# A change to a kernel

A Trainium2 kernel in raw Bass. Each change is traced through the code before it is run; then its result is given, and at the end why.

## The inputs

From the reference program:

~~~python
kernel_name = 'mk_gnn_preln_d1_gnn_r8_00ccca'
_drawn_inputs = setup_inputs
def setup_inputs(seed: int=0):
    np.random.seed(seed)
    _w = jnp.asarray
    def _rec_inputs():
        import jax
        import jax.numpy as jnp
        _gk = jax.random.key(seed)
        x = -0.0003713 + 1 * jax.random.normal(jax.random.fold_in(_gk, 1), (6250, 256), jnp.float32)
        _s = jax.random.randint(jax.random.fold_in(_gk, 2), (50000,), 0, 6250, jnp.int32)
        _d = jax.random.randint(jax.random.fold_in(_gk, 3), (50000,), 0, 6250, jnp.int32)
        _loop = jnp.arange(6250, dtype=jnp.int32)
        src = jnp.concatenate([_s, _d, _loop])
        dst = jnp.concatenate([_d, _s, _loop])
        _o = jnp.argsort(dst, stable=True)
        src = src[_o]
        dst = dst[_o]
        edge_attr_64 = -9.77346e-05 + 0.999888 * jax.random.normal(jax.random.fold_in(_gk, 12), (106250, 64), jnp.float32)
        return (x, src, dst, edge_attr_64)
    x, src, dst, edge_attr_64 = _rec_inputs()
    def _L0_gnn_setup():
        import jax, jax.numpy as jnp
        import numpy as np
        ALPHA = 0.2
        key = jax.random.key(seed)
        ks = jax.random.split(key, 6)
        N, E, F_IN, F_OUT, E_DIM = (6250, 100000, 256, 256, 64)
        h = jax.random.normal(ks[0], (N, F_IN), dtype=jnp.float32)
        e_feat = jax.random.normal(ks[1], (E, E_DIM), dtype=jnp.float32)
        W = jax.random.normal(ks[2], (F_OUT, F_IN), dtype=jnp.float32) * (1.0 / np.sqrt(F_IN))
        A = jax.random.normal(ks[3], (1, 2 * F_OUT + E_DIM), dtype=jnp.float32) * 0.05
        src = jax.random.randint(ks[4], (E,), 0, N, dtype=jnp.int32)
        dst = jax.random.randint(ks[5], (E,), 0, N, dtype=jnp.int32)
        return {'h': h, 'e_feat': e_feat, 'W': W, 'A': A, 'src': src, 'dst': dst}
    _L0_gnn_all = _L0_gnn_setup()
    _L0_gnn_in = {k: v for k, v in _L0_gnn_all.items() if k in ('W', 'A')}
    del _L0_gnn_all
    return {'x': x, 'src': src, 'dst': dst, 'edge_attr_64': edge_attr_64, 'L0_gnn_W': _L0_gnn_in['W'], 'L0_gnn_A': _L0_gnn_in['A']}
def setup_inputs(seed=0):
    import zlib
    import numpy as np
    out = dict(_drawn_inputs(seed))
    spreads = {}
    factors = {}
    for name, (base, spread) in spreads.items():
        noise = np.random.default_rng([zlib.crc32(name.encode()), seed]).standard_normal(out[name].shape)
        drawn = base * np.exp(spread * noise) if base else spread * noise
        out[name] = jnp.asarray(drawn.astype(out[name].dtype))
    for name, factor in factors.items():
        out[name] = (out[name] * factor).astype(out[name].dtype)
    return out
~~~

## The kernel

This version passes the check below. Parts that the changes do not touch are left out, as marked.

~~~python
from contextlib import ExitStack
import concourse.bass as bass
from concourse import mybir
from concourse.alu_op_type import AluOpType as ALU
ACT = mybir.ActivationFunctionType
F32 = mybir.dt.float32
BF16 = mybir.dt.bfloat16
I32 = mybir.dt.int32
I16 = mybir.dt.int16
AX = mybir.AxisListType
SLOPE = 0.2
EPS = 1e-5
BIG = 2.0 ** 100
TINY = 1e-30
UNROLL = 4
HALO = 64
SHARED = 6
PAD_NODE = 10 ** 6
def on_row(table, index_column):
    return dict(in_=table, in_offset=bass.IndirectOffsetOnAxis(ap=index_column, axis=0), out_offset=None)
class Step:
    def __init__(self, c, i=None):
        self.c, self.i = c, i
    def times(self, m, add=0):
        rest = m * self.c + add
        if self.i is None:
            return rest
        assert rest >= 0, "a wait's value stays above zero"
        return UNROLL * m * self.i + rest
    def turns(self, n, d=0):
        rest = (self.c + d) // n
        return rest if self.i is None else UNROLL // n * self.i + rest
    def plus(self, d):
        return Step(self.c + d, self.i)
def wait(engine, semaphore, value):
    if not isinstance(value, int) or value > 0:
        engine.wait_ge(semaphore, value)
def gnn_kernel(nc, x, src, dst, edge_attr, W, A, out):
    N, F = x.shape
    E, FE = edge_attr.shape
    WN = CH = 125
    NW, NC = N // WN, E // CH
    assert N == NW * WN and E == NC * CH and F == 256
    KF = F // 128
    ONE, S, ROW = F, F + 1, F + 2
# ... lines 46 to 53 left out
    G = NC // NW
    NB = NW + 1
    FRONT = 192
    PADDED = FRONT + CH * (NB * G - 2) + CH + HALO
# ... lines 58 to 66 left out
    dst16_pad = nc.dram_tensor("dst16_pad", (NB * G * CH,), I16).ap()
    table = nc.dram_tensor("node_table", (N, ROW), F32).ap()
    state = nc.dram_tensor("node_state", (N, ST), F32).ap()
    with ExitStack() as top:
        def sb(name, shape, dt, where=top):
            return where.enter_context(nc.sbuf_tensor(name, shape, dt))
        def ps(name, shape, where=top):
            return where.enter_context(nc.psum_tensor(name, shape, F32))
        def sem(name, where=top):
            return where.enter_context(nc.semaphore(name))
        x_all = sb("x_all", [WN, NW, F], F32)
        d_all = sb("d_all", [WN, NW], F32)
        d3 = sb("d3", [WN, NW + 3, 3], BF16)
        node_id = sb("node_id", [WN, NW + 3], F32)
        iota = sb("iota", [CH, 3 * WN], F32)
        src_all = sb("src_all", [CH, NC], I32)
        rel_all = sb("rel_all", [CH, NB * G], F32)
        flag = sb("flag", [1, 1], I32)
        ae_bc = sb("ae_bc", [WN, FE], F32)
        WT = sb("WT", [128, KF, F], F32)
        ident = sb("ident", [128, 128], F32)
        with ExitStack() as ctx:
# ... lines 89 to 106 left out
            first_node = sb("first_node", [CH, NB, G], I32, ctx)
# ... lines 108 to 172 left out
            def steps(engine, one):
                for k in range(NS):
                    one(Step(k))
            with nc.Block() as block:
                @block.sync
                def _(sp):
# ... lines 179 to 188 left out
                    for p, n in ((0, FRONT_P), (FRONT_P, CH - 1 - FRONT_P)):
                        sp.dma_start(line[p:p + n, :], bass.AP(tensor=dst.tensor, offset=dst.offset + EP * p,
# ... lines 191 to 215 left out
                def _(pool):
# ... lines 217 to 224 left out
                    nc.gpsimd.iota(first_node[:], pattern=[[WN, NB], [0, G]], base=0,
# ... lines 226 to 229 left out
                    nc.gpsimd.tensor_copy(node_id[:], node_i[:]).then_inc(iotas, 1)
# ... lines 231 to 234 left out
                    def one(k):
                        h = k.c % NH
                        for j, (t0, t1, ready, value) in enumerate((
# ... lines 238 to 242 left out
                            pool.dma_start(table_tiles[:, bass.ds(k.times(NT, t0), t1 - t0), :],
                                           hs[:, h, t0:t1, :]).then_inc(table_out[h][j], 16)
                    one(Step(0))
# ... lines 246 to 252 left out
                    for k in range(1, NS):
                        one(Step(k))
# ... lines 255 to 259 left out
                def _(pe):
# ... lines 261 to 314 left out
                    for k in range(NS):
                        if k == 2:
                            turn_rows()
                        one(Step(k))
# ... lines 319 to 321 left out
                def _(act):
# ... lines 323 to 331 left out
                    def relu(k, j):
# ... lines 333 to 337 left out
                        nc.scalar.activation(hs[:, k.c % NH, j, 0:F], x_all[:, bass.ds(k.times(NT, j), 1), :]
                                             .rearrange("p a f -> p (a f)"), ACT.Relu,
                                             bias=shift[:, h, j:j + 1], scale=rstd[:, h, j:j + 1]).then_inc(h_made, 1)
# ... lines 341 to 344 left out
                    def one(k):
                        for j in range(2, 8):
# ... lines 347 to 349 left out
                            if j == 7 and k.c + 1 < NS:
                                root(k.plus(1))
# ... lines 352 to 354 left out
                        if k.c + 1 < NS:
                            relu(k.plus(1), 0)
                            relu(k.plus(1), 1)
                        wait(act, dots_done, k.times(1, 1))
                        nc.scalar.copy(hs[:, k.c % NH, 0:ON_PE, S], dots_ps[:, :, 0]).then_inc(s_kept, 1)
                        nc.scalar.copy(d_all[:, bass.ds(k.times(NT), ON_PE)], dots_ps[:, :, 1]).then_inc(dots_free, 1)
# ... lines 361 to 364 left out
                    root(Step(0))
                    act.wait_ge(hs_set, 1)
                    relu(Step(0), 0)
                    relu(Step(0), 1)
# ... lines 369 to 377 left out
                def _(dve):
# ... lines 379 to 387 left out
                    def edges():
# ... lines 389 to 391 left out
                        for q in range(2):
                            dve.wait_ge(rows_turned, 3 + q)
                            cols = slice(1 + 5 * RB * q, 1 + 5 * RB * (q + 1))
# ... lines 395 to 399 left out
                        for n, (what, op) in enumerate((
                                (rel[:, 1:NB, 0], ALU.min), (rel[:, 0:NW, SHARED + 1], ALU.min),
# ... lines 402 to 410 left out
                    def normal(k, dots_of=None):
# ... lines 412 to 415 left out
                        for j in range(NT):
                            if j % GRP == 0:
                                wait(dve, x_in[h][j // GRP], 32 * k.turns(2, 2))
                            nc.vector.bn_stats(stats[:, j, :], x_all[:, bass.ds(k.times(NT, j), 1), :]
# ... lines 420 to 453 left out
                        scale = link(lambda: nc.vector.scalar_tensor_tensor(
                            out=rstd[:, h], in0=nt["step"][:], scalar=1.5, in1=nt["inv"][:], op0=ALU.add, op1=ALU.mult))
                        between(5)
                        reads(scale)
# ... lines 458 to 460 left out
                        assert n[0] == links
                    nc.vector.memset(line[96:CH, EP:EP + HALO], PAD_NODE).then_inc(line_set, 1)
                    nc.vector.memset(hs[:, :, :, ONE], 1.0).then_inc(hs_set, 1)
                    nc.vector.memset(ones[:], 1.0).then_inc(ones_made, 1)
                    nc.vector.memset(d3[:], 0.0).then_inc(split, 1)
                    nc.vector.memset(rel_all[:], -float(PAD_NODE)).then_inc(rows_kept, 1)
                    normal(Step(0))
                    dve.wait_ge(uv_summed, 1)
                    nc.vector.tensor_copy(uv_col[:].rearrange("p f s -> p (f s)"), uv_ps).then_inc(uv_kept, 1)
                    dve.wait_ge(uv_bc_summed, 1)
                    nc.vector.tensor_copy(uv_bc[:], uv_bc_ps[:]).then_inc(uv_bc_kept, 1)
                    dve.wait_ge(uv_bc_kept, 1)
                    def one(k):
                        wait(dve, dots_moved, k.times(1, 1))
                        if k.c + 1 < NS:
                            normal(k.plus(1), k)
                        for n in range(6 if k.c + 1 < NS else 0, 2 * ON_DVE):
                            dot(k, n // 2, n % 2)
                        wait(dve, dots_made, k.times(2 * ON_DVE, 2 * ON_DVE))
                        nc.vector.tensor_copy(d_all[:, bass.ds(k.times(NT, ON_PE), ON_DVE)],
                                              dots[:]).then_inc(dots_moved, 1)
                    dve.sem_inc(dots_moved, 1)
                    for k in range(NS):
                        if k == NS - 1:
                            edges()
                        one(Step(k))
                    dve.wait_ge(dots_free, NS + 1)
                    dve.wait_ge(dots_moved, NS + 1)
                    dve.wait_ge(bad_turned, 1)
                    nc.vector.tensor_reduce(bad_row[:, 0:1], bad_ps, AX.X, ALU.max).then_inc(bads, 1)
                    dve.wait_ge(bads, 4)
                    nc.vector.tensor_scalar(flag[:], bad_row[:, 0:1], 0.0, None, ALU.is_gt).then_inc(bads, 1)
                    high, mid, low_part = (d3[:, 1:NW + 1, k] for k in range(3))
                    for n, ins in enumerate((
                            lambda: nc.vector.tensor_copy(high, d_all[:]),
                            lambda: nc.vector.tensor_tensor(rest[:, 0], d_all[:], high, ALU.subtract),
                            lambda: nc.vector.tensor_copy(mid, rest[:, 0]),
                            lambda: nc.vector.tensor_tensor(rest[:, 1], rest[:, 0], mid, ALU.subtract),
                            lambda: nc.vector.tensor_copy(low_part, rest[:, 1]))):
                        dve.wait_ge(split, n + 1)
                        ins().then_inc(split, 1)
        shared = dict(locals())
        sorted_path(nc, shared)
        general_path(nc, shared)
def sorted_path(nc, g):
    x_all, d3, node_id, iota, ae_bc, WT, ident = (g[k] for k in (
        "x_all", "d3", "node_id", "iota", "ae_bc", "WT", "ident"))
    src_all, rel_all, flag = (g[k] for k in ("src_all", "rel_all", "flag"))
    table, dst_pad, dst16_pad = (g[k] for k in ("table", "dst_pad", "dst16_pad"))
    FRONT_P = g["FRONT_P"]
    edge_attr, out = (g[k] for k in ("edge_attr", "out"))
    WN, CH, NW, NC, NB, G, F, FE, KF, ROW, S, FRONT = (g[k] for k in (
        "WN", "CH", "NW", "NC", "NB", "G", "F", "FE", "KF", "ROW", "S", "FRONT"))
    GE = G * CH
    WIDE = CH + 2 * HALO
    LEFT, RIGHT = SHARED + 1, SHARED - 1
    chunk_list = ([(-1, G - RIGHT + b) for b in range(RIGHT)] + [(0, b) for b in range(G)]
                  + [(1, b) for b in range(LEFT)])
    PER_WINDOW = len(chunk_list)
    parts = [range(0, 6), range(6, 12), range(12, 17), range(17, 22), range(22, PER_WINDOW)]
    EARLY = 4
    assert RIGHT + G == 22
    def in_window(w, n):
        kb, b = chunk_list[n]
        if w.i is not None:
            return True
        return 0 <= G * (w.c + kb) - 1 + b < NC
    with ExitStack() as ctx:
        def sb(name, shape, dt):
            return ctx.enter_context(nc.sbuf_tensor(name, shape, dt))
        def ps(name, shape):
            return ctx.enter_context(nc.psum_tensor(name, shape, F32))
        def sem(name):
            return ctx.enter_context(nc.semaphore(name))
        FULL = 128
        rows = sb("gathered_rows", [FULL, UNROLL, G, ROW], F32)
        index = sb("index", [FULL, UNROLL, G], I32)
        ef = sb("ef", [CH, 2, G, FE], F32)
        ef_a = sb("ef_a", [CH, G, FE], F32)
        ee = sb("ee", [CH, 2, G], F32)
# ... lines 541 to 547 stand in the diff
        cut = sb("cut", [G, 2, WIDE - 1], F32)
        fwd = sb("fwd", [G, WIDE], F32)
        bwd = sb("bwd", [G, WIDE], F32)
        top = sb("top", [G, CH], F32)
        both = sb("both", [CH, 2, G], F32)
        leaky = sb("leaky", [CH, 2, G], F32)
        below = sb("below", [CH, G], F32)
        ex = sb("ex", [CH, 2, G], F32)
        rel = sb("rel", [CH, 2, G], F32)
        wts = sb("wts", [CH, PER_WINDOW, WN], F32)
        den = sb("den", [WN, 2], F32)
        agg = sb("agg", [WN, F], F32)
        aggT = sb("aggT", [128, KF, WN], F32)
        o = sb("o", [WN, 2, F], F32)
        acc = ps("acc", [WN, 2, 512])
        z_ps = ps("z_ps", [WN, F])
        aggT_ps = ps("aggT_ps", [128, KF, WN])
        d_ps = ps("d_ps", [CH, 2, 512])
        turn_bank = ps("turn_bank", [CH, 512])
        three_ps = turn_bank[0:G, 0:3 * CH]
        wide_ps = three_ps[:, CH - HALO:2 * CH + HALO]
        top_ps = turn_bank[:, 3 * CH:3 * CH + G]
        ae_ps = ps("ae_ps", [CH, FE])
        loaded = [sem(f"loaded{h}") for h in range(2)]
        prepared = sem("prepared")
        index_made = sem("index_made")
        index_cleared = sem("index_cleared")
        gathered = [sem(f"gathered{s}") for s in range(UNROLL)]
        slot_free = sem("slot_free")
        ef_a_made = sem("ef_a_made")
        ee_made = sem("ee_made")
        ae_kept = sem("ae_kept")
        r_cleared = sem("r_cleared")
# ... lines 581 to 586 stand in the diff
        fall_made = sem("fall_made")
        scanned = sem("scanned")
        top_made = sem("top_made")
        top_turned = sem("top_turned")
        near_made = sem("near_made")
        both_made = sem("both_made")
        leaky_made = sem("leaky_made")
        below_made = sem("below_made")
        ex_made = sem("ex_made")
        rel_kept = sem("rel_kept")
        wts_made = sem("wts_made")
        wts_used = sem("wts_used")
        den_made = sem("den_made")
        agg_made = sem("agg_made")
        agg_turned = sem("agg_turned")
        aggT_kept = sem("aggT_kept")
        z_made = sem("z_made")
        o_made = sem("o_made")
        stored = [sem(f"stored{h}") for h in range(2)]
        pool_at = sem("pool_at")
        pe_at = sem("pe_at")
        def steps(engine, one):
            turns = (NW - 2) // UNROLL - 1
            for c in range(UNROLL):
                one(Step(c))
            with engine.Fori(0, turns) as i:
                for c in range(UNROLL):
                    one(Step(UNROLL + c, i))
            for c in range(UNROLL + UNROLL * turns, NW + 2):
                one(Step(c))
        def has(k, d, n):
            return k.i is not None or 0 <= k.c + d < n
        def if_sorted(engine, body):
            bad = engine.value_load(flag[0:1, 0:1], min_val=0, max_val=1)
            with engine.If(bad == 0):
                body()
            with engine.Else():
                engine.nop()
        with nc.Block() as block:
            @block.sync
            def _(sp):
                def load(k):
                    h = k.c % 2
                    edges = k.times(GE)
                    wait(sp, prepared, k.times(1, -1))
                    if has(k, 0, NW):
                        for p, n in ((0, FRONT_P), (FRONT_P, CH - FRONT_P)):
                            sp.dma_start(ef[p:p + n, h], edge_attr[bass.ds(edges, GE), :].rearrange(
                                "(g p) c -> p g c", p=CH)[p:p + n]).then_inc(loaded[h], 16)
                    sp.dma_start(dst_bc[:, h], dst16_pad[bass.ds(edges, GE)].partition_broadcast(128)
                                 ).then_inc(loaded[h], 16)
                    sp.dma_start(dst_wide[:, h], wide_rows(dst_pad, k)).then_inc(loaded[h], 16)
                def wide_rows(padded, k):
                    at = padded[bass.ds(k.times(GE, FRONT - CH - HALO), (G - 1) * CH + WIDE)]
                    return bass.AP(tensor=at.tensor, offset=at.offset, ap=[[CH, G], [1, WIDE]])
                def one(k):
                    h = k.c % 2
                    if has(k, 2, NB):
                        load(k.plus(2))
                    if has(k, -2, NW):
                        w = k.plus(-2)
                        wait(sp, o_made, k.times(1, -1))
                        for p, n in ((0, FRONT_P), (FRONT_P, WN - FRONT_P)):
                            sp.dma_start(out[bass.ds(w.times(WN, p), n), :], o[p:p + n, h]).then_inc(stored[h], 16)
                def body():
                    load(Step(0))
                    load(Step(1))
                    steps(sp, one)
                    sp.wait_ge(stored[0], 32 * ((NW + 1) // 2))
                    sp.wait_ge(stored[1], 32 * (NW // 2))
                if_sorted(sp, body)
            @block.gpsimd
            def _(pool):
                def one(k):
                    s = k.c % UNROLL
                    if not has(k, 0, NW):
                        return
                    wait(pool, slot_free, k.times(1, 1))
                    wait(pool, index_made, k.times(1, 1))
                    pool.sem_inc(pool_at, 1)
                    for j in range(G):
                        pool.indirect_dma_start(out=rows[:, s, j, :],
                                                **on_row(table, index[:, s, j:j + 1])).then_inc(gathered[s], 16)
                def body():
                    nc.gpsimd.memset(index[:], 0).then_inc(index_cleared, 1)
                    pool.sem_inc(slot_free, UNROLL)
                    steps(pool, one)
                if_sorted(pool, body)
            @block.tensor
# ... lines 676 to 682 stand in the diff
                        hot = [(is_dst[:, CH * b:CH * b + CH], 1)]
                        if b < LEFT:
                            hot.append((is_dst[:, GE + CH * b:GE + CH * b + CH], 0))
                        if b >= G - RIGHT:
                            at = GE + CH * (LEFT + b - (G - RIGHT))
                            hot.append((is_dst[:, at:at + CH], 2))
                        for n, (one_hot, w) in enumerate(hot):
                            mm = nc.tensor.matmul(d_ps[:, h, 3 * b:3 * b + 3], one_hot, d3_now[:, h, w, :],
                                                  start=(n == 0), stop=(n == len(hot) - 1))
                    mm.then_inc(d_summed, 1)
                def sums(w, part):
                    mine = [n for n in parts[part] if in_window(w, n)]
                    if mine:
                        wait(pe, wts_made, w.times(5, part))
                    first = next(n for n in range(PER_WINDOW) if in_window(w, n))
                    last = max(n for n in range(PER_WINDOW) if in_window(w, n))
                    for n in mine:
                        kb, b = chunk_list[n]
                        chunk = G * (w.c + kb) - 1 + b
                        mm = nc.tensor.matmul(acc[:, w.c % 2, 0:F + 1], wts[:, n, :],
                                              rows[0:CH, chunk // G % UNROLL, chunk % G, 0:F + 1],
                                              start=(n == first), stop=(n == last))
                    if mine:
                        mm.then_inc(wts_used, 1)
                    if part == 0 and mine:
                        pe.wait_ge(wts_used, w.times(5, 0))
                        pe.sem_inc(slot_free, 1)
                def wide(k):
                    h = k.c % 2
                    if has(k, 0, NW):
                        wait(pe, r_made, k.times(1, 1))
                    wait(pe, r_passed, k.times(1))
                    wait(pe, both_made, k.times(1))
                    for n in range(3):
                        mm = nc.tensor.transpose(three_ps[:, CH * n:CH * n + CH], r[:, h, n:n + G], ident[0:CH, 0:CH])
                    mm.then_inc(wide_turned, 1)
                def turn_agg(k):
                    wait(pe, agg_made, k.times(1, 1))
                    wait(pe, aggT_kept, k.times(1))
                    for c in range(KF):
                        mm = nc.tensor.transpose(aggT_ps[:, c, :], agg[:, 128 * c:128 * c + 128], ident[0:WN, 0:WN])
                    mm.then_inc(agg_turned, 1)
                def outer(k):
                    wait(pe, aggT_kept, k.times(1, 1))
                    wait(pe, o_made, k.times(1))
                    for c in range(KF):
                        mm = nc.tensor.matmul(z_ps[:], aggT[:, c, :], WT[:, c, :], start=(c == 0), stop=(c == KF - 1))
                    mm.then_inc(z_made, 1)
                def one(k):
                    w = k.plus(-1)
                    last = k.i is None and k.c == NB - 1
                    if last:
                        wide(k)
                    if has(k, -1, NW):
                        wait(pe, agg_made, k.times(1, -2))
                        sums(w, 0)
                        sums(w, 1)
                    if has(k, -2, NW):
                        turn_agg(k.plus(-2))
                    if has(k, -1, NW):
                        sums(w, 2)
                    if has(k, -2, NW):
                        outer(k.plus(-2))
                    if has(k, 0, NB) and not last:
                        wide(k)
                    if has(k, -1, NW):
                        sums(w, 3)
                    if has(k, 0, NB):
                        wait(pe, top_made, k.times(1, 1))
                        pe.sem_inc(pe_at, 1)
                        nc.tensor.transpose(top_ps, top[:], ident[0:G, 0:G]).then_inc(top_turned, 1)
                    if has(k, 1, NB):
                        targets(k.plus(1))
                    if has(k, -1, NW):
                        sums(w, 4)
                def body():
                    targets(Step(0))
                    steps(pe, one)
                if_sorted(pe, body)
            @block.scalar
# ... lines 763 to 768 stand in the diff
                        indices(k.plus(2))
                    if has(k, -2, NW):
                        wait(act, den_made, k.times(2, -2))
                        wait(act, agg_turned, k.times(1, -2))
                        nc.scalar.mul(agg[:], acc[:, h, 0:F], den[:, 1:2]).then_inc(agg_made, 1)
                        wait(act, agg_turned, k.times(1, -1))
                        wait(act, z_made, k.times(1, -2))
                        nc.scalar.copy(aggT[:].rearrange("p k n -> p (k n)"),
                                       aggT_ps[:].rearrange("p k n -> p (k n)")).then_inc(aggT_kept, 1)
# ... lines 778 to 807 stand in the diff
                    if has(k, 0, NW):
                        nc.vector.tensor_tensor(ef_a[:], ef[:, h], ae_ps[:].unsqueeze(1).broadcast_to([CH, G, FE]),
                                                ALU.mult).then_inc(ef_a_made, 1)
                    dve.wait_ge(fall_made, k.times(2, 1))
                    nc.vector.tensor_scalar(cut[:, h, :], fall[:], BIG, None, ALU.mult).then_inc(fall_made, 1)
                    if has(k, 0, NW):
                        dve.wait_ge(ef_a_made, k.times(1, 1))
                        nc.vector.tensor_reduce(ee[:, h, :], ef_a[:], AX.X, ALU.add).then_inc(ee_made, 1)
                    dve.wait_ge(fall_made, k.times(2, 2))
                    dve.sem_inc(prepared, 1)
                def weights(w, part):
                    mine = [n for n in parts[part] if in_window(w, n)]
                    if not mine:
                        return
                    wait(dve, wts_used, w.times(5, part - 5) if w.i is not None or w.c else 0)
                    for n in mine:
                        kb, b = chunk_list[n]
                        h = (w.c + kb) % 2
                        at = WN * (1 - kb)
                        ins = nc.vector.tensor_scalar(wts[:, n, :], iota[:, at:at + WN], rel[:, h, b:b + 1],
                                                      ex[:, h, b:b + 1], ALU.is_equal, ALU.mult)
                    ins.then_inc(wts_made, 1)
                def one(k):
                    h = k.c % 2
                    if has(k, -2, NW):
                        dve.wait_ge(wts_used, k.times(5, -6))
                        nc.vector.tensor_scalar(den[:, 0:1], acc[:, h, F:F + 1], TINY, None, ALU.max).then_inc(den_made, 1)
                        dve.wait_ge(den_made, k.times(2, -3))
                        nc.vector.reciprocal(den[:, 1:2], den[:, 0:1]).then_inc(den_made, 1)
                    if has(k, 0, NB):
                        dve.wait_ge(d_summed, k.times(1, 1))
# ... lines 839 to 846 stand in the diff
                        dve.wait_ge(ee_made, k.times(1, 1))
                        nc.vector.tensor_tensor(r[:, h, 2:G + 2], rows[0:CH, s, :, S], ee[:, h, :],
                                                ALU.add).then_inc(r_made, 1)
                        dve.wait_ge(r_made, k.times(1, 1))
                        nc.vector.tensor_copy(r[:, 1 - h, 0:2], r[:, h, G:G + 2]).then_inc(r_passed, 1)
                    if has(k, 0, NB):
                        wait(dve, r_passed, k.times(1))
                        dve.wait_ge(d_kept, k.times(1, 1))
                        nc.vector.tensor_tensor(both[:, 0, :], r[:, h, 1:G + 1], d_dst[:], ALU.add).then_inc(near_made, 1)
                        dve.wait_ge(wide_turned, k.times(1, 1))
                        nc.vector.tensor_tensor_scan(fwd[:, 1:HALO + CH], cut[:, h, 0:HALO + CH - 1],
                                                     wide_ps[:, 1:HALO + CH], -BIG, ALU.add, ALU.max)
                        nc.vector.tensor_tensor_scan(bwd[:, WIDE - 2:HALO - 1:-1], cut[:, h, WIDE - 2:HALO - 1:-1],
                                                     wide_ps[:, WIDE - 2:HALO - 1:-1], -BIG, ALU.add,
                                                     ALU.max).then_inc(scanned, 1)
                        dve.wait_ge(scanned, k.times(1, 1))
                        nc.vector.tensor_tensor(top[:], fwd[:, HALO:HALO + CH], bwd[:, HALO:HALO + CH],
                                                ALU.max).then_inc(top_made, 1)
                        dve.wait_ge(top_turned, k.times(1, 1))
                        nc.vector.tensor_tensor(both[:, 1, :], top_ps, d_dst[:], ALU.add).then_inc(both_made, 1)
                        dve.wait_ge(near_made, k.times(1, 1))
                        dve.wait_ge(both_made, k.times(1, 1))
                        nc.vector.scalar_tensor_tensor(out=leaky[:], in0=both[:], scalar=SLOPE, in1=both[:],
                                                       op0=ALU.mult, op1=ALU.max).then_inc(leaky_made, 1)
                        dve.wait_ge(leaky_made, k.times(1, 1))
                        nc.vector.tensor_tensor(below[:], leaky[:, 0], leaky[:, 1], ALU.subtract).then_inc(below_made, 1)
                        dve.wait_ge(ex_made, k.times(1, 1))
                        dve.wait_ge(rel_kept, k.times(1, 1))
                    if has(k, -1, NW):
                        weights(k.plus(-1), EARLY)
                    if has(k, 0, NW):
                        for part in range(EARLY):
                            weights(k, part)
                    if has(k, -2, NW):
                        dve.wait_ge(z_made, k.times(1, -1))
                        wait(dve, stored[h], 32 * k.turns(2, -2))
                        nc.vector.tensor_tensor(o[:, h, :], z_ps[:], x_all[:, bass.ds(k.times(1, -2), 1), :]
                                                .rearrange("p a f -> p (a f)"), ALU.add).then_inc(o_made, 1)
# ... lines 885 to 895 stand in the diff
def general_path(nc, g):
    x_all, d_all, ae_bc, WT, ident, flag = (g[k] for k in ("x_all", "d_all", "ae_bc", "WT", "ident", "flag"))
    table, state, src, dst, edge_attr, out = (g[k] for k in ("table", "state", "src", "dst", "edge_attr", "out"))
    S, WN, CH, NW, NC, F, FE, KF, ROW, ST, N = (g[k] for k in ("S", "WN", "CH", "NW", "NC", "F", "FE", "KF", "ROW", "ST", "N"))
    DEN, MAX, DCOL = F, F + 1, F + 2
    with ExitStack() as ctx:
        def sb(name, shape, dt):
            return ctx.enter_context(nc.sbuf_tensor(name, shape, dt))
        def ps(name, shape):
            return ctx.enter_context(nc.psum_tensor(name, shape, F32))
        def sem(name):
            return ctx.enter_context(nc.semaphore(name))
        first = sb("first", [WN, 10, ST], F32)
        later = sb("later", [CH, CH], F32)
        ones = sb("g_ones", [CH, CH], F32)
        si = sb("si", [CH, 1], I32)
        di = sb("di", [CH, 1], I32)
        ef = sb("g_ef", [CH, FE], F32)
        efj = sb("g_efj", [CH, FE], F32)
        hg = sb("hg", [CH, ROW], F32)
        sg = sb("sg", [CH, ST], F32)
        sn = sb("sn", [CH, ST], F32)
        col = sb("col", [CH, 8], F32)
        arg = sb("arg", [CH, 2], F32)
        ex = sb("g_ex", [CH, 2], F32)
        rep = sb("rep", [CH, 2, CH], F32)
        row = sb("row", [CH, 2, CH], F32)
        eq = sb("eq", [CH, CH], F32)
        m1 = sb("m1", [CH, CH], F32)
        m2 = sb("m2", [CH, CH], F32)
        wt = sb("g_wt", [CH, CH], F32)
        dup = sb("dup", [CH, CH], F32)
        so = sb("so", [CH, 1], I32)
        row_ps = ps("row_ps", [CH, 2, CH])
        sum_ps = ps("sum_ps", [CH, F + 1])
        st = sb("st", [WN, ST], F32)
        rden = sb("g_rden", [WN, 2], F32)
        agg = sb("g_agg", [WN, F], F32)
        aggT = sb("g_aggT", [128, KF, WN], F32)
        ob = sb("g_ob", [WN, F], F32)
        aggT_ps = ps("g_aggT_ps", [128, KF, WN])
        z_ps = ps("g_z_ps", [WN, F])
        made = sem("g_made")
        first_out = sem("g_first_out")
        loaded = sem("g_loaded")
        gathered = sem("g_gathered")
        rows_turned = sem("g_rows_turned")
        rep_made = sem("g_rep_made")
        first_ready = sem("g_first_ready")
        arg_made = sem("g_arg_made")
        ex_made = sem("g_ex_made")
        wt_made = sem("g_wt_made")
        summed = sem("g_summed")
        v = sem("g_v")
        new_state = sem("g_new_state")
        scattered = sem("g_scattered")
        state_in = sem("g_state_in")
        agg_made = sem("g_agg_made")
        agg_turned = sem("g_agg_turned")
        aggT_kept = sem("g_aggT_kept")
        z_made = sem("g_z_made")
        den_made = sem("g_den_made")
        ob_made = sem("g_ob_made")
        pool_at = sem("g_pool_at")
        stored = sem("g_stored")
        chunk_ops = 14
        def if_unsorted(engine, body):
            bad = engine.value_load(flag[0:1, 0:1], min_val=0, max_val=1)
            with engine.If(bad == 1):
                body()
            with engine.Else():
                engine.nop()
        with nc.Block() as block:
            @block.sync
            def _(sp):
                def body():
                    sp.sem_inc(first_out, 16)
                    with sp.Fori(0, 5) as b:
                        sp.wait_ge(first_ready, b + 1)
                        sp.dma_start(state.rearrange("(t p) f -> p t f", p=WN)[:, bass.ds(10 * b, 10), :],
                                     first[:]).then_inc(first_out, 16)
                    sp.wait_ge(first_out, 16 * 6)
                    def load(c):
                        sp.dma_start(si[:], src[bass.ds(CH * c, CH)].rearrange("(p a) -> p a", a=1)).then_inc(loaded, 16)
                        sp.dma_start(di[:], dst[bass.ds(CH * c, CH)].rearrange("(p a) -> p a", a=1)).then_inc(loaded, 16)
                        sp.dma_start(ef[:], edge_attr[bass.ds(CH * c, CH), :]).then_inc(loaded, 16)
# ... lines 982 to 988 left out
                    with sp.Fori(0, NW) as w:
                        sp.wait_ge(ob_made, w + 1)
                        sp.dma_start(st[:], state[bass.ds(WN * w, WN), :]).then_inc(state_in, 16)
                        sp.wait_ge(ob_made, w + 2)
                        sp.dma_start(out[bass.ds(WN * w, WN), :], ob[:]).then_inc(stored, 16)
# ... lines 994 to 996 left out
            def _(pool):
                def body():
# ... lines 999 to 1003 left out
                    with pool.Fori(0, NC) as c:
                        pool.wait_ge(loaded, 48 * c + 48)
# ... lines 1006 to 1010 left out
                        pool.indirect_dma_start(out=state, out_offset=bass.IndirectOffsetOnAxis(ap=so[:], axis=0),
# ... lines 1012 to 1046 left out
            def _(dve):
                def body():
# ... lines 1049 to 1054 left out
                    with dve.Fori(0, 5) as b:
                        dve.wait_ge(first_out, 16 * b + 16)
                        nc.vector.tensor_copy(first[:, :, DCOL], d_all[:, bass.ds(10 * b, 10)]).then_inc(first_ready, 1)
                    with dve.Fori(0, NC) as c:
# ... lines 1059 to 1064 left out
                        dve.wait_ge(loaded, 48 * c + 48)
# ... lines 1066 to 1076 left out
                        then(nc.vector.tensor_scalar(eq[:], row[:, 0, :], dstf, None, ALU.is_equal))
# ... lines 1078 to 1096 left out
                    with dve.Fori(0, NW) as w:
# ... lines 1098 to 1106 left out
                        nc.vector.tensor_tensor(ob[:], z_ps[:], x_all[:, bass.ds(w, 1), :].rearrange("p a f -> p (a f)"),
# ... lines 1108 to 1123 left out
~~~

## The check

Each version is built for the chip and then run in the instruction-level simulator with its race detector on. The run must end, and the outputs must be finite and agree with the reference within bounds. A version can fail by a data race, a semaphore race, a deadlock, NaN or inf, wrong values, a read of memory that it has not written, or a refusal by the build. The simulator fills memory that was never written with NaN and refuses most reads of bytes that still belong to an earlier tile.

## Change 1, to the kernel above

~~~diff
--- before.py
+++ after.py
@@ -541,7 +541,10 @@
         r = sb("r", [CH, 2, G + 2], F32)
         dst_bc = sb("dst_bc", [128, 2, GE], I16)
         is_dst = sb("is_dst", [WN, GE + (LEFT + RIGHT) * CH], BF16)
+        apart = sb("apart", [WN, GE + (LEFT + RIGHT) * CH], BF16)
+        one_col = sb("one_col", [WN, 1], F32)
         d3_now = sb("d3_now", [WN, 2, 3, 3], BF16)
+        id_now = sb("id_now", [WN, 2, 3], F32)
         d_dst = sb("d_dst", [CH, G], F32)
         dst_wide = sb("dst_wide", [G, 2, WIDE], I32)
         fall = sb("fall", [G, WIDE - 1], F32)
@@ -581,6 +584,10 @@
         r_made = sem("r_made")
         r_passed = sem("r_passed")
         wide_turned = sem("wide_turned")
+        one_set = sem("one_set")
+        id_kept = sem("id_kept")
+        d3_kept = sem("d3_kept")
+        apart_made = sem("apart_made")
         is_dst_made = sem("is_dst_made")
         d_summed = sem("d_summed")
         d_kept = sem("d_kept")
@@ -676,7 +683,8 @@
             def _(pe):
                 def targets(k):
                     h = k.c % 2
-                    wait(pe, is_dst_made, k.times(1, 1))
+                    wait(pe, d3_kept, k.times(1, 1))
+                    wait(pe, is_dst_made, k.times(3, 3))
                     wait(pe, d_kept, k.times(1, -1))
                     here = [b for b in range(G) if k.i is not None or k.c < 2 or G * k.c - 1 + b < NC]
                     for b in here:
@@ -763,6 +771,26 @@
             def _(act):
                 def indices(k):
                     nc.scalar.copy(index[0:CH, k.c % UNROLL, :], src_all[:, bass.ds(k.times(G), G)]).then_inc(index_made, 1)
+                views = ((slice(0, GE), slice(0, GE), 1),
+                         (slice(GE, GE + LEFT * CH), slice(0, LEFT * CH), 0),
+                         (slice(GE + LEFT * CH, None), slice(GE - RIGHT * CH, GE), 2))
+                def one_hots(k):
+                    h = k.c % 2
+                    n_loads = 4
+                    if has(k, 0, NW):
+                        act.wait_ge(loaded[h], 16 * n_loads * k.turns(2, 2))
+                    else:
+                        act.wait_ge(loaded[h], 16 * (n_loads * k.turns(2) + 2))
+                    wait(act, is_dst_made, k.times(3))
+                    wait(act, id_kept, k.times(1, 1))
+                    for to, of, w in views:
+                        nc.scalar.activation(apart[:, to], dst_bc[0:WN, h, of], ACT.Abs, scale=-1.0,
+                                             bias=id_now[:, h, w:w + 1]).then_inc(apart_made, 1)
+                    wait(act, d_summed, k.times(1))
+                    act.wait_ge(apart_made, k.times(3, 3))
+                    for to, of, w in views:
+                        nc.scalar.activation(is_dst[:, to], apart[:, to], ACT.Relu, scale=-1.0,
+                                             bias=one_col[:]).then_inc(is_dst_made, 1)
                 def one(k):
                     h = k.c % 2
                     if has(k, 2, NW):
@@ -778,30 +806,32 @@
                     if has(k, 0, NB):
                         wait(act, below_made, k.times(1, 1))
                         nc.scalar.activation(ex[:, h, :], below[:], ACT.Exp).then_inc(ex_made, 1)
+                    if has(k, 2, NB):
+                        one_hots(k.plus(2))
                 def body():
                     act.wait_ge(index_cleared, 1)
                     indices(Step(0))
                     indices(Step(1))
+                    act.wait_ge(one_set, 1)
+                    one_hots(Step(0))
+                    one_hots(Step(1))
                     steps(act, one)
                 if_sorted(act, body)
             @block.vector
             def _(dve):
-                def hot(k):
+                def ids(k):
+                    h = k.c % 2
+                    wait(dve, d_summed, k.times(1, -1))
+                    wait(dve, apart_made, k.times(3, -3))
+                    nc.vector.tensor_copy(id_now[:, h], node_id[:, bass.ds(k.times(1), 3)]).then_inc(id_kept, 1)
+                    nc.vector.tensor_copy(d3_now[:, h], d3[:, bass.ds(k.times(1), 3), :]).then_inc(d3_kept, 1)
+                def edge_terms(k):
                     h = k.c % 2
                     n_loads = 4
                     if has(k, 0, NW):
                         dve.wait_ge(loaded[h], 16 * n_loads * k.turns(2, 2))
                     else:
                         dve.wait_ge(loaded[h], 16 * (n_loads * k.turns(2) + 2))
-                    wait(dve, d_summed, k.times(1))
-                    for to, of, w in ((slice(0, GE), slice(0, GE), 1),
-                                      (slice(GE, GE + LEFT * CH), slice(0, LEFT * CH), 0),
-                                      (slice(GE + LEFT * CH, None), slice(GE - RIGHT * CH, GE), 2)):
-                        nc.vector.tensor_scalar(is_dst[:, to], dst_bc[0:WN, h, of],
-                                                node_id[:, bass.ds(k.times(1, w), 1)], None, ALU.is_equal)
-                    nc.vector.tensor_copy(d3_now[:, h], d3[:, bass.ds(k.times(1), 3), :]).then_inc(is_dst_made, 1)
-                def edge_terms(k):
-                    h = k.c % 2
                     wait(dve, fall_made, k.times(2))
                     nc.vector.tensor_tensor(fall[:], dst_wide[:, h, 0:WIDE - 1], dst_wide[:, h, 1:WIDE],
                                             ALU.subtract).then_inc(fall_made, 1)
@@ -839,8 +869,8 @@
                         nc.vector.tensor_reduce(d_dst[:], d_ps[:, h, 0:3 * G].rearrange("p (g c) -> p g c", c=3), AX.X, ALU.add).then_inc(d_kept, 1)
                         wait(dve, wts_made, k.times(5, -2))
                         nc.vector.tensor_copy(rel[:, h, :], rel_all[:, bass.ds(k.times(G), G)]).then_inc(rel_kept, 1)
-                    if has(k, 1, NB):
-                        hot(k.plus(1))
+                    if has(k, 2, NB):
+                        ids(k.plus(2))
                     if has(k, 0, NW):
                         s = k.c % UNROLL
                         dve.wait_ge(gathered[s], 16 * G * k.turns(UNROLL, UNROLL))
@@ -885,11 +915,14 @@
                     if has(k, 1, NB):
                         edge_terms(k.plus(1))
                 def body():
+                    nc.vector.memset(one_col[:], 1.0).then_inc(one_set, 1)
                     nc.vector.tensor_copy(ae_ps[:], ae_bc[:]).then_inc(ae_kept, 1)
                     nc.vector.memset(r[:], 0.0).then_inc(r_cleared, 1)
                     dve.wait_ge(ae_kept, 1)
                     dve.wait_ge(r_cleared, 1)
-                    hot(Step(0))
+                    ids(Step(0))
+                    ids(Step(1))
+                    dve.wait_ge(apart_made, 3)
                     edge_terms(Step(0))
                     steps(dve, one)
                 if_sorted(dve, body)
~~~

### Trace

1. Hunks in order.
 - Buffers `apart` [125, GE+12·CH] BF16, `one_col` [125,1] F32 and `id_now` [125,2,3] F32 are added.
 - Semaphores `one_set`, `id_kept`, `d3_kept`, `apart_made` are added.
 - PE `targets` waits `d3_kept` k+1 and `is_dst_made` 3k+3, in place of `is_dst_made` k+1.
 - ACT gains `one_hots`: three Abs into `apart`, then three Relu into `is_dst`. It is called for steps 0 and 1 before the loop and for k+2 at the end of `one(k)`.
 - DVE loses `hot` and gains `ids` (`id_now`, `d3_now`). `edge_terms` takes over the `loaded` wait.
 - `one` calls `ids(k+2)` where it called `hot(k+1)`.
 - The DVE prologue sets `one_col`, runs `ids(0)` and `ids(1)`, and waits `apart_made` 3.

2. Sizes. E=106250 and CH=125 give NC=850. NW=50, G=17, GE=2125, NB=51, LEFT=7, RIGHT=5. The width of `is_dst` is 2125+1500=3625, so `apart` adds 7250 bytes per partition. The outer buffers are about 63,118 bytes: `x_all` 51200, `rel_all` 3468, `src_all` 3400, `WT` 2048, `iota` 1500 and small ones. The sorted path has `rows` 70176, `wts` 14500, `ef` 8704, `dst_bc` 8500, two of 7250, `ef_a` 4352 and the rest, about 133,700. The total is near 196,800 bytes. The Trainium skill's SBUF page gives about 208 KiB (212,992) usable on trn2, so some 16,000 bytes remain, more than padding of about 45 tensors would take.

3. Operands. The Abs input is `dst_bc[0:WN, h, of]`, int16 in SBUF. Bias `id_now[:, h, w:w+1]` is [125,1] fp32, and scale is an immediate. The view lengths 2125, 875 and 625 match on both sides and add up to 3625. Abs and Relu are fillers in every table set by the ScalarE page, so Exp stays in the same set.

4. Are the values right? Abs gives |id − dst|, which is 0 only on equality and otherwise an integer of at least 1. Rounding to BF16 keeps 0 and 1 exact and never takes a larger integer below 1. Relu(1 − a) is then 1 or 0, exactly what `is_equal` gave. Pad ids follow the same equality. The one-hot is unchanged.

5. Who writes the new names first? `one_col` is set by memset, and ACT waits `one_set` 1. `id_now` is written by `ids(k)`, and ACT waits `id_kept` k+1. `d3_now` is written by `ids(k)`, and PE waits `d3_kept` k+1. `apart` is written by Abs, and ACT waits `apart_made` 3k+3 before Relu. `node_id` has 53 columns, and step 50 reads 50..52.

6. Reuse of `id_now[h]`: `ids(m)` waits `apart_made` 3m−3, which is the Abs of steps up to m−2, the last user of that half. Reuse of `d3_now[h]`: it waits `d_summed` m−1, targets up to m−2. Steps 0 and 1 have values of zero or less and skip the wait; they fill distinct halves. For m=2 the waits are 3 and 1, so targets(0) and Abs(0) are done.

7. Reuse of the single `apart` and `is_dst`. Abs(k) waits `is_dst_made` 3k, so the Relus of step k−1 have read `apart`. Relu(k) waits `d_summed` k, so targets(k−1) has read `is_dst`. PE's wait of 3k+3 cannot be met by Relus of step k+1, since those follow `d_summed` k+1.

8. Does removing `hot` break reuse of `dst_bc`? SP `load(k)` waits only `prepared` k−1, raised by DVE in `edge_terms(k-2)`, yet ACT now reads the buffer. `ids(k-1)` in DVE `one(k-3)` covers Abs only up to k−3, one short. However, the same `one(k-3)` has `dve.wait_ge(ex_made, k.times(1, 1))`, meaning ex of step k−3. ACT reaches that Exp after `one_hots(k-2)` at the end of its `one(k-4)`, and inside that call ACT itself waited `apart_made` 3(k−2)+3. So Abs(k−2) completed before that Exp issued, then came DVE's wait, then `edge_terms(k-2)`, then `prepared`. For k=2 the prologue's `dve.wait_ge(apart_made, 3)` does it. For k=3, DVE `one(0)` waits ex(0), after `one_hots(1)`. Numeric middle case k=20: Abs(18) is in ACT `one(16)`, Exp(17) in `one(17)`, and `edge_terms(18)` in DVE `one(17)`. The chain orders every trip.

9. Can `loaded[h]` be overtaken at ACT? Load k+2 into the same half starts after `prepared` k+1, which follows Abs(k) by step 8, so ACT's wait has already passed. Step 49 (h=1) waits 16·4·25=1600. Step 50 has no `ef` loads and waits 16·(4·25+2)=1632; SP issues two there. `edge_terms` waits the same values, so `ef` and `dst_wide` reads keep their guard.

10. Deadlock, prologue. DVE does `ids(0)` and `ids(1)` with no wait. ACT runs `one_hots(0)`, reaching `is_dst_made` 3. PE targets(0) runs and `d_summed` becomes 1. ACT `one_hots(1)` passes its `d_summed` 1 and its `is_dst_made` 3. DVE passes `apart_made` 3 and runs `edge_terms(0)`.

11. Deadlock, trip k. DVE `one(k)` needs `d_summed` k+1, from targets(k) in PE `one(k-1)`, which needs Relu(k) from ACT `one(k-2)` and `ids(k)` from DVE `one(k-2)`. `ids(k+2)` needs `apart_made` 3k+3, also ACT `one(k-2)`. DVE then needs Exp(k), which ACT gives before `one_hots(k+2)`. ACT's `one_hots(k+2)` needs `ids(k+2)` (already issued in DVE `one(k)`), load k+2 (needs `edge_terms(k)` from DVE `one(k-1)`), and targets(k+1) in PE `one(k)`. That PE point needs `top_made` k+1, `wts_made` of window k−1 parts up to 3, and `agg_made`/`aggT_kept` of k−2, which ACT issues before its Exp(k). `sums(w, 4)` comes after targets. No wait points back at its own consequence.

12. Tail. The Fori covers steps 4..47 (11 turns), so calls reach 49. Step 48 is unrolled and calls `one_hots(50)` and `ids(50)`: waits `d_summed` 50 and 49, `apart_made` 147, `id_kept` 51. PE `one(49)` runs targets(50) with `is_dst_made` 153. Steps 49..51 add none. In the loop each rest is positive, since c is at least 6 after plus(2), so the assertion holds.

13. PSUM banks and matmul flags are untouched, and `d_ps` keeps its `d_kept` wait. Four semaphores are added; the full count cannot be formed from the printed lines.

14. Weighing: no step ended in a fault. The riskiest new access is ACT's read of `dst_bc` against the next load, closed by DVE's `ex_made` wait ahead of `edge_terms`. The forecast is that the version builds, runs to the end and agrees with the reference.

Verdict before the run: it passes the check (chance of passing: 87 in 100).

### Result

The version passed the check. It also gave the right result on a Trainium2 chip.

## Why change 1 passed

A near version failed with a data race:

~~~text
RaceCondition: Single-core race (core 0)
WRITE(dst_bc) without proper synchronization with prior op READ(dst_bc) which is Activation instruction #97, but this WRITE is only synchronized with Activation instructions through #94. The current op is SDMA packets on HWDGE queue of SP (qSPDynamicHW) engines 0,1,2,3,4,5,6,7,8,9,10,11,12,13,14,15 (#41 on engine 0).
Prior Instruction I-2592 : ACT Activation wait:S[id_kept]>=1 out=[dt.bfloat16@apart_set:[[3625, 125], [1, 2125]]] in=[dt.int16@dst_bc_set:[[4250, 125], [1, 2125]], dt.float32@id_now_set+1:[[6, 125], [1, 1]], -1, 0] func=ActivationFunctionType.Abs  update:S[apart_made]++1
[cut]
~~~

From that version to this one:

~~~diff
--- before.py
+++ after.py
@@ -923,4 +923,5 @@
                     ids(Step(0))
                     ids(Step(1))
+                    dve.wait_ge(apart_made, 3)
                     edge_terms(Step(0))
                     steps(dve, one)
~~~

The change moves the reads of `dst_bc` from DVE (`hot`) to ACT (`one_hots`). SP still refills the buffer on `wait(sp, prepared, k.times(1, -1))`, and DVE raises `prepared` in `edge_terms`. So, with SP's wait unchanged, some DVE wait ahead of that raise must cover the Abs reads.

The easiest place to break is the first refill of half 0. Load 2 waits `prepared` 1, raised by `edge_terms(Step(0))`. Before that, `ids(Step(0))` and `ids(Step(1))` skip their `apart_made` waits (-3 and 0), so only `dve.wait_ge(apart_made, 3)` proves that Abs of step 0 has read the buffer.

The near version lacks exactly that line. Its message shows an SP write of `dst_bc` against an Activation Abs with `S[id_kept]>=1` and 2125 columns: the first view of step 0. The Abs waited for load 0, and load 1 fills the other half, so the first write that can meet this read is load 2; the message has the write ordered only through #94 while the read is #97.

Later refills rest on `dve.wait_ge(ex_made, k.times(1, 1))`. For load 3, Exp of step 0 follows `one_hots(Step(1))`, which waited `apart_made` 6, and `edge_terms` of step 1 comes after that wait.

In the starting kernel `hot` read the buffer on DVE itself, ahead of `edge_terms`. The deciding order comes from the code; the message confirms the rule.

The trace in hindsight. The forecast was right. Step 8 decided it: load k needs Abs of k-2, `ids` of k-1 covers only up to k-3, and `ex_made` supplies the missing step, with `apart_made` 3 for load 2. Recounted: 196,800 bytes, waits 1600, 1632, 147 and 153, and turns over 4..47 all hold. Step 4's "Pad ids follow the same equality" rests partly on left-out lines that build the padded int16 ids, and step 13 left the semaphore total open; the passing run settles both for the checker, and the chip run gave the right result.

To carry over. When a read of a DMA-filled buffer moves to another engine while the refill still waits on the old engine's semaphore, check that the old engine waits for the new reader before raising it, and check the prologue separately, where the first waits have values of zero or less and are skipped.
